# A change to a kernel

A Trainium2 kernel in raw Bass. Each change is traced through the code before it is run; then its result is given, and at the end why.

## The inputs

From the reference program:

~~~python
kernel_name = 'mk_gnn_ffn_d4_gnn_r8_fc1d30'
~~~

The reference program's inputs, by name, type and shape:

~~~text
x: float32 [512, 512]
src: int32 [8704]
dst: int32 [8704]
edge_attr_2: float32 [8704, 2]
edge_weight: float32 [8704]
L0_gnn_Wq: float32 [512, 512]
L0_gnn_bq: float32 [512]
L0_gnn_Wk: float32 [512, 512]
L0_gnn_bk: float32 [512]
L0_gnn_Wv: float32 [512, 512]
L0_gnn_bv: float32 [512]
L0_gnn_Wo: float32 [512, 512]
L0_gnn_bo: float32 [512]
L0_ffn_ln1_g: float32 [512]
L0_ffn_ln1_b: float32 [512]
L0_ffn_Wq: float32 [512, 512]
L0_ffn_bq: float32 [512]
L0_ffn_Wk: float32 [512, 512]
L0_ffn_bk: float32 [512]
L0_ffn_Wv: float32 [512, 512]
L0_ffn_bv: float32 [512]
L0_ffn_Wo: float32 [512, 512]
L0_ffn_bo: float32 [512]
L0_ffn_gate_W: float32 [512, 8]
L0_ffn_gate_b: float32 [8]
L0_ffn_W1: float32 [8, 512, 2048]
L0_ffn_b1: float32 [8, 2048]
L0_ffn_W2: float32 [8, 2048, 512]
L0_ffn_b2: float32 [8, 512]
L1_gnn_Wl: float32 [3, 512, 512]
L1_gnn_bl: float32 [3, 512]
L1_gnn_Wr: float32 [3, 512, 512]
L1_gnn_br: float32 [3, 512]
L1_gnn_We: float32 [3, 2, 512]
L1_gnn_att: float32 [3, 512]
L1_gnn_b_out: float32 [3, 512]
L1_gnn_gamma: float32 [3, 512]
L1_gnn_beta: float32 [3, 512]
L1_ffn_ln_g: float32 [512]
L1_ffn_ln_b: float32 [512]
L1_ffn_attn_w: float32 [512, 512]
L1_ffn_attn_b: float32 [512]
L1_ffn_gate_w: float32 [8, 512]
L1_ffn_fc1_w: float32 [8, 2048, 512]
L1_ffn_fc1_b: float32 [8, 2048]
L1_ffn_fc2_w: float32 [8, 512, 2048]
L1_ffn_fc2_b: float32 [8, 512]
L1_ffn_next_w: float32 [512, 512]
L1_ffn_next_b: float32 [512]
L2_gnn_weight: float32 [512, 512]
L2_gnn_bias: float32 [512]
L2_ffn_gate_w: float32 [512, 16]
L2_ffn_w1: float32 [16, 512, 256]
L2_ffn_b1: float32 [16, 256]
L2_ffn_w2: float32 [16, 256, 512]
L2_ffn_b2: float32 [16, 512]
L2_ffn_sw1: float32 [512, 256]
L2_ffn_sb1: float32 [256]
L2_ffn_sw2: float32 [256, 512]
L2_ffn_sb2: float32 [512]
L3_gnn_gate_W: float32 [512, 4]
L3_gnn_gate_b: float32 [4]
L3_gnn_Wl: float32 [4, 2, 512, 512]
L3_gnn_bl: float32 [4, 2, 512]
L3_gnn_Wr: float32 [4, 2, 512, 512]
L3_ffn_router_w: float32 [8, 512]
L3_ffn_w_gate: float32 [8, 512, 1024]
L3_ffn_w_up: float32 [8, 512, 1024]
L3_ffn_w_down: float32 [8, 1024, 512]
~~~

## The kernel

This version passes the check below. Parts that the changes do not touch are left out, as marked.

~~~python
from contextlib import ExitStack
import concourse.bass as bass
import numpy as np
from concourse import mybir
F32 = mybir.dt.float32
F16 = mybir.dt.float16
BF16 = mybir.dt.bfloat16
I32 = mybir.dt.int32
U32 = mybir.dt.uint32
ALU = mybir.AluOpType
ACT = mybir.ActivationFunctionType
AX = mybir.AxisListType
P = 128
N = 512
D = 512
# ... lines 16 to 19 left out
EA = EB + T
# ... lines 21 to 27 left out
DEEP = 8
FAR_AHEAD = 16
QUAD = 4
LAG = QUAD + 1
# ... lines 32 to 34 left out
        self.sem, self.base = sem, 0
    def at(self, n):
        return self.base + n
# ... lines 38 to 49 left out
def later(step, first):
    return not isinstance(step, int) or step >= first
# ... lines 52 to 55 left out
def sb(c, k, name, shape, dt=F32):
    k.uid += 1
    return c.enter_context(k.nc.sbuf_tensor(f"{name}_{k.uid}", shape, dt))
# ... lines 59 to 61 left out
def constants(k, edges):
    with k.nc.Block() as block:
        @block.gpsimd
        def _(gp):
            ch = Chain(gp, k.pool_step)
            gp.iota(k.ramp_i[:], pattern=[[1, N]], base=0, channel_multiplier=0)
            gp.iota(k.node_i[:], pattern=[[P, T]], base=0, channel_multiplier=1).then_inc(k.ready.sem, 1)
# ... lines 69 to 97 left out
class EdgeSort:
# ... lines 99 to 111 left out
        self.junk, self.starts = sb(c, k, "junk", [P, ET]), sb(c, k, "starts", [P, ET])
        self.slot_f, self.own = sb(c, k, "slot_f", [P, ET]), sb(c, k, "own", [P, EA])
    def vector(self, v):
# ... lines 115 to 131 left out
        for b in range(T):
            last = v.tensor_scalar(self.junk[:], self.starts[:], n_b[:, b:b + 1], None, ALU.is_lt, ALU.add,
                                   accum_out=tiles[:, b:b + 1])
# ... lines 135 to 169 left out
    def pool(self, gp, n):
        k = self.k
        if self.sent == 0:
            gp.wait_ge(k.counted.sem, k.counted.at(2))
# ... lines 174 to 203 left out
def adjacency(k, edges):
    nc = k.nc
    with ExitStack() as c:
# ... lines 207 to 258 left out
        with nc.Block() as block:
            @block.scalar
            def _(a):
                for t in range(T):
                    a.activation(k.C[:, t, :], k.ps[:, t, :], ACT.Copy).then_inc(k.copied.sem, 1)
# ... lines 264 to 363 left out
def attention(k, w, mask, base, out):
    nc = k.nc
    with ExitStack() as c:
# ... lines 367 to 408 left out
        with nc.Block() as block:
            @block.tensor
            def _(pe):
# ... lines 412 to 418 left out
                def weigh(h):
                    lo, f = (h % 2) * HD, h // 2
                    pe.wait_ge(k.probs.sem, k.probs.at(h + 1))
                    for m in range(T):
                        if h or m >= 2:
                            n = T * h + m - 2
                            q = k.turned[m % 2]
                            pe.wait_ge(q.sem, q.at(n // 2 + 1))
                        for t in range(T):
                            i = pe.transpose(k.ps[:, 4 + m % 2, t * P:(t + 1) * P],
                                             E[h % 2][:, t, m * P:(m + 1) * P], k.ident[:])
# ... lines 430 to 432 left out
                    for m in range(T):
                        q = k.turned[m % 2]
# ... lines 435 to 437 left out
                    i.then_inc(k.av.sem, 1)
# ... lines 439 to 447 left out
            def _(v):
                ch = Chain(v, k.dve_step)
                def maxima(h):
# ... lines 451 to 460 left out
                    v.tensor_scalar(mx[:, s, :], mx[:, s, :], -1.0, None, ALU.mult).then_inc(k.maxed.sem, 1)
                def norm(h):
# ... lines 463 to 469 left out
                    last.then_inc(k.probs.sem, 1)
                def turn(h):
                    for m in (1, 3):
                        v.wait_ge(k.tp.sem, k.tp.at(T * h + m + 1))
                        if h:
                            v.wait_ge(k.av.sem, k.av.at(h))
                        v.tensor_copy(PT[:, m, :], k.ps[:, 5, :]).then_inc(k.turned[1].sem, 1)
# ... lines 477 to 487 left out
            def _(a):
                for h in range(HEADS):
                    s = h % 2
                    a.wait_ge(k.maxed.sem, k.maxed.at(h + 1))
                    for t in range(T):
                        i = a.activation(E[s][:, t, :], E[s][:, t, :], ACT.Exp, bias=mx[:, s, t:t + 1],
                                         accum_out=den[:, s, t:t + 1])
                    i.then_inc(k.exped.sem, 1)
                    for m in (0, 2):
                        a.wait_ge(k.tp.sem, k.tp.at(T * h + m + 1))
                        if h:
                            a.wait_ge(k.av.sem, k.av.at(h))
                        a.activation(PT[:, m, :], k.ps[:, 4, :], ACT.Copy).then_inc(k.turned[0].sem, 1)
                    if h % 2:
                        a.wait_ge(k.av.sem, k.av.at(h + 1))
                        a.activation(OT[:, h // 2, :], k.ps[:, 6 + (h // 2) % 2, :],
                                     ACT.Copy).then_inc(k.heads.sem, 1)
        done((k.mm, T * HEADS + 1), (k.ready, T * HEADS), (k.maxed, HEADS), (k.exped, HEADS), (k.probs, HEADS),
             (k.tp, T * HEADS), (k.turned[0], 2 * HEADS), (k.turned[1], 2 * HEADS), (k.av, HEADS),
             (k.heads, HEADS // 2), (k.slot[3], 16))
def routing(k, c, cols, gate, bias, width, how, choices):
# ... lines 509 to 515 left out
    at = sb(c, k, "at", [P, T, 8], U32)
# ... lines 517 to 519 left out
    with nc.Block() as block:
# ... lines 521 to 534 left out
        def _(v):
            ch = Chain(v, k.dve_step)
# ... lines 537 to 593 left out
def dispatch(k, c, masks, choices, granules, rows, spread):
# ... lines 595 to 605 left out
    with nc.Block() as block:
        @block.vector
        def _(v):
            ch = Chain(v, k.dve_step)
# ... lines 610 to 648 left out
        def _(gp):
            gp.wait_ge(k.copied.sem, k.copied.at(1))
            for q in range(choices):
                for t in range(T):
                    gp.indirect_dma_start(spread, bass.IndirectOffsetOnAxis(ap=slot[:, t, q:q + 1].bitcast(U32), axis=0),
                                          rows[:, t, :], None).then_inc(k.gathered.sem, 16)
            gp.wait_ge(k.gathered.sem, k.gathered.at(16 * T * choices))
    done((k.ready, 1), (k.mm, 1), (k.copied, 1), (k.gathered, 16 * T * choices))
    return slot, own_i
def experts(k, c, granules, own, spread, result, w, hidden, gated, beside=None):
# ... lines 659 to 663 left out
    W1 = [[sb(c, k, "w1", [P, T, hidden]) for _ in range(ins)] for _ in range(2)]
# ... lines 665 to 687 left out
    with nc.Block() as block:
        @block.sync
        def _(sp):
            used = used_granules(sp)
            def loads(g, u, j):
                e = sp.value_load(own[0:1, bass.ds(g, 1)], min_val=0, max_val=EXPERTS - 1)
                src = ((w["Wg"], w["Wu"]) if gated else (w["W1"],))
                if later(g, 2):
                    sp.wait_ge(k.heads.sem, k.heads.at(-1) + g)
                sp.dma_start(tok[u][:], spread[bass.ds(g * P, P), :]).then_inc(first[u].sem, 16)
                if not gated:
                    sp.dma_start(b1[u][:], w["b1"][bass.ds(e, 1)].rearrange("a p m -> p (a m)")
                                 ).then_inc(first[u].sem, 16)
                for at, ticker in ((0, first[u]), (half, second[u])):
                    for q in range(ins):
                        sp.dma_start(W1[u][q][:, :, at:at + half], src[q][bass.ds(e, 1)].rearrange(
                            "a (k p) n -> p (a k) n", p=P)[:, :, at:at + half]).then_inc(ticker.sem, 16)
                sp.dma_start(W2[u][:], (w["Wd"] if gated else w["W2"])[bass.ds(e, 1)].rearrange(
                    "a (k p) n -> p (a k) n", p=P)).then_inc(third[u].sem, 16)
                if not gated:
                    sp.dma_start(b2[u][:], w["b2"][bass.ds(e, 1), :].to_broadcast([P, D])
                                 ).then_inc(third[u].sem, 16)
            def step(g, u, j):
                if not later(g, least):
# ... lines 712 to 723 left out
        def _(pe):
            used = used_granules(pe)
            def products(g, u, j):
                pe.wait_ge(first[u].sem, first[u].at(n_first) + j * n_first)
                for f in range(T):
                    m = pe.transpose(k.ps[:, 0, f * P:(f + 1) * P], tok[u][:, f * P:(f + 1) * P], k.ident[:])
                m.then_inc(k.tp.sem, 1)
                pe.wait_ge(k.turned[0].sem, k.turned[0].at(1) + g)
                for q in range(QT_):
                    if q == QT_ // 2:
                        pe.wait_ge(second[u].sem, second[u].at(n_second) + j * n_second)
                    for i in range(ins):
# ... lines 736 to 739 left out
                        for s in range(T):
                            for f in range(T):
                                m = pe.matmul(k.ps[:, b, s * P:(s + 1) * P],
                                              W1[u][i][:, f, (q * T + s) * P:(q * T + s + 1) * P],
                                              tokT[:, f, :], start=(f == 0), stop=(f == T - 1))
                    m.then_inc(k.mm.sem, 1)
                if beside is not None and not later(g, 1):
                    beside.tensor(pe)
                pe.wait_ge(third[u].sem, third[u].at(n_third) + j * n_third)
                if later(g, 2):
# ... lines 750 to 755 left out
            def step(g, u, j):
                if not later(g, least):
# ... lines 758 to 767 left out
        def _(a):
            used = used_granules(a)
            signal = k.exped if gated else k.copied
            def hidden_tiles(g, u, j):
                if later(g, 1):
                    a.wait_ge(k.out.sem, k.out.at(0) + g)
                for q in range(QT_):
                    a.wait_ge(k.mm.sem, k.mm.at(q + 1) + g * QT_)
                    if gated:
                        if q or later(g, 1):
# ... lines 778 to 784 left out
            def step(g, u, j):
                if not later(g, least):
# ... lines 787 to 794 left out
        def _(v):
            used = used_granules(v)
            def rows_of_granule(g, u, j):
                v.wait_ge(k.tp.sem, k.tp.at(1) + g)
                if later(g, 1):
                    v.wait_ge(k.mm.sem, k.mm.at(0) + g * QT_)
                v.tensor_copy(tokT[:].rearrange("p k n -> p (k n)"), k.ps[:, 0, :]).then_inc(k.turned[0].sem, 1)
                if gated:
                    if later(g, 1):
# ... lines 804 to 808 left out
                if beside is not None and not later(g, 1):
                    beside.vector(v)
                v.wait_ge(k.out.sem, k.out.at(1) + g)
                if later(g, 2):
# ... lines 813 to 817 left out
            def step(g, u, j):
                if not later(g, least):
# ... lines 820 to 822 left out
                with v.Else():
                    v.wait_ge(k.heads.sem, k.heads.at(0) + g)
                    v.sem_inc(k.turned[0].sem, 1)
# ... lines 826 to 830 left out
        def _(gp):
            def step(g, u, j):
                gp.wait_ge(k.heads.sem, k.heads.at(1) + g)
                gp.dma_start(result[bass.ds(g * P, P), :], y[u][:]).then_inc(k.pool_stored[u].sem, 16)
            for g in range(granules):
                step(g, g % 2, g // 2)
                if beside is not None:
                    beside.pool(gp, -(-ET // (least + 3)))
            for u in range(2):
                gp.wait_ge(k.pool_stored[u].sem, k.pool_stored[u].at(16 * ((granules + 1 - u) // 2)))
    n0, n1 = (granules + 1) // 2, granules // 2
    done(*[(t[u], n * (n0, n1)[u]) for t, n in ((first, n_first), (second, n_second), (third, n_third))
           for u in range(2)],
         (k.tp, granules), (k.turned[0], granules),
         (k.mm, QT_ * granules), (k.copied, QT_ * granules), (k.out, granules), (k.heads, granules),
         (k.pool_stored[0], 16 * n0), (k.pool_stored[1], 16 * n1), (k.exped, QT_ * granules if gated else 0))
def combine(k, c, slot, wt, choices, result):
    with k.nc.Block() as block:
        back = [sb(c, k, "back", [P, T, D]) for _ in range(choices)]
        @block.gpsimd
        def _(gp):
            for q in range(choices):
                for t in range(T):
                    gp.indirect_dma_start(back[q][:, t, :], None, result,
                                          bass.IndirectOffsetOnAxis(ap=slot[:, t, q:q + 1].bitcast(U32), axis=0)
                                          ).then_inc(k.gathered.sem, 16)
        @block.vector
        def _(v):
            ch = Chain(v, k.dve_step)
# ... lines 860 to 877 left out
def gat_setup(k, c, edges):
# ... lines 879 to 886 left out
    with ExitStack() as c2:
# ... lines 888 to 893 left out
        with nc.Block() as block:
# ... lines 895 to 902 left out
            def _(gp):
                gp.memset(k.we[:], 0.0).then_inc(k.ready.sem, 1)
                gp.memset(k.eaT[:], 0.0).then_inc(k.maxed.sem, 1)
            @block.vector
            def _(v):
                ch = Chain(v, k.dve_step)
# ... lines 909 to 912 left out
                last.then_inc(k.probs.sem, 1)
                with v.Fori(0, EA // 4) as j:
                    for u in range(4):
                        i = j * 4 + u
                        m = v.tensor_scalar(oh[:, bass.ds(i, 1), :].rearrange("p a n -> p (a n)"), k.ramp[:, 0:P],
                                            k.dst_f[:, bass.ds(i, 1)], None, ALU.is_equal)
# ... lines 919 to 929 left out
            def _(pe):
                pe.wait_ge(k.probs.sem, k.probs.at(1))
                for q in range(EA // 4):
                    if q >= 2:
                        pe.wait_ge(k.turned[0].sem, k.turned[0].at(q - 1))
                        pe.wait_ge(k.turned[1].sem, k.turned[1].at(q - 1))
# ... lines 936 to 943 left out
            def _(a):
                a.wait_ge(k.maxed.sem, k.maxed.at(1))
                for q in range(EA // 4):
                    a.wait_ge(k.mm.sem, k.mm.at(q + 1))
                    a.activation(k.eaT[0:12, q * G4:(q + 1) * G4], k.psb[0:12, q % 2, 0:G4],
                                 ACT.Copy).then_inc(k.turned[0].sem, 1)
                    a.wait_ge(k.tp.sem, k.tp.at(q + 1))
                    a.activation(k.oht[:, q * G4:(q + 1) * G4], k.psb[:, 2 + q % 2, 0:G4],
                                 ACT.Copy).then_inc(k.turned[1].sem, 1)
        done((k.loaded, 16), (k.copied, EA // 4), (k.ready, 2), (k.stored[0], 96), (k.maxed, 1), (k.probs, 1),
             (k.mm, EA // 4), (k.tp, EA // 4), (k.turned[0], EA // 4), (k.turned[1], EA // 4),
# ... lines 955 to 969 left out
def walk_edges(eng, k, step, lag=0, deep=DEEP):
    def own(i, n):
        return None if lag is None else dst_tiles(eng, k, i - lag if later(i, 1) else i, n)
    def at(tiles, u):
        return None if lag is None or u < 0 else tiles[u:]
# ... lines 975 to 987 left out
def gat_layer(k, l, norm_before, rows_in, cols_in):
    nc = k.nc
    W1 = D + 1
    XL, H2, att, b_out, eac, L, sdot, me, M, prod, mc, mrest, mp, hi16, XP, ap = (k.gat[n] for n in (
        "XL", "H2", "att", "b_out", "eac", "L", "sdot", "me", "M", "prod", "mc", "mrest", "mp", "hi16", "XP", "ap"))
    with ExitStack() as c:
        with ExitStack() as c2:
# ... lines 995 to 997 left out
            def weights(sp):
                for dst, src in ((bl[:], bcast(k.i["L1_gnn_bl"][l])), (br[:], bcast(k.i["L1_gnn_br"][l])),
                                 (att[:], bcast(k.i["L1_gnn_att"][l])), (b_out[:], bcast(k.i["L1_gnn_b_out"][l])),
# ... lines 1001 to 1004 left out
                    sp.dma_start(W[j][:], rows_of(m[l])).then_inc(k.slot[j].sem, 16)
            norm_before(weights)
            XR = sb(c2, k, "xr", [P, T, W1])
            wc = sb(c2, k, "wc", [P, 2])
            junk = sb(c2, k, "junk", [P, D])
            with nc.Block() as block:
                @block.sync
                def _(sp):
                    for j, m in enumerate((k.i["L1_gnn_gamma"], k.i["L1_gnn_beta"])):
                        sp.dma_start(k.gat["gb"][j][:], bcast(m[l])).then_inc(k.stored[1].sem, 16)
                    sp.wait_ge(k.probs.sem, k.probs.at(1))
                    sp.dma_start(k.xl_d.rearrange("(k p) n -> p k n", p=P), XL[:]).then_inc(k.stored[0].sem, 16)
                    sp.wait_ge(k.stored[0].sem, k.stored[0].at(16))
                    sp.wait_ge(k.stored[1].sem, k.stored[1].at(32))
                @block.tensor
                def _(pe):
                    for j in range(2):
                        pe.wait_ge(k.slot[j].sem, k.slot[j].at(16))
                        mm_rows(pe, k, 4 * j, cols_in, W[j]).then_inc(k.mm.sem, 1)
                    pe.wait_ge(k.ready.sem, k.ready.at(1))
                    per_edge(pe, k, 0, ap)
                @block.vector
                def _(v):
                    ch = Chain(v, k.dve_step)
                    v.wait_ge(k.loaded.sem, k.loaded.at(96))
                    for q in range(2):
                        ch.link(v.scalar_tensor_tensor(junk[:], web[:, q, :], 0.2, att[:], ALU.mult, ALU.mult,
                                                       accum_out=wc[:, q:q + 1]))
                    ch.link(v.tensor_scalar(eac[:], k.ea[:, :, 0], wc[:, 0:1], None, ALU.mult))
                    v.memset(M[:], -NEG)
                    ch.link(v.scalar_tensor_tensor(eac[:], k.ea[:, :, 1], wc[:, 1:2], eac[:], ALU.mult, ALU.add))
                    for j, (x, b) in enumerate(((XL, bl), (XR, br))):
                        v.wait_ge(k.mm.sem, k.mm.at(j + 1))
                        for t in range(T):
                            last = v.tensor_tensor(x[:, t, 0:D], k.ps[:, 4 * j + t, :], b[:], ALU.add)
                        ch.link(last)
                        for t in range(T):
                            last = v.scalar_tensor_tensor(junk[:], x[:, t, 0:D], 0.2, att[:], ALU.mult, ALU.mult,
                                                          accum_out=x[:, t, D:W1])
                            if t < T - 1:
                                ch.link(last)
                        last.then_inc(k.probs.sem, 1)
                        v.wait_ge(k.probs.sem, k.probs.at(j + 1))
                    split3(v, ch, [ap[:, :, q] for q in range(3)], XR[:, :, D], mrest[:])
                    v.tensor_copy(mrest[:, 0:1], ap[:, 0, 0:1]).then_inc(k.ready.sem, 1)
                    split3(v, ch, [XP[:, q] for q in range(3)], XR[:, :, 0:D], XR[:, :, 0:D])
                    pick_own(v, ch, k, 0, me, prod)
                    ch.link(v.tensor_tensor(eac[:], eac[:], me[:], ALU.add))
                    ch.close()
# ... lines 1054 to 1130 stand in the diff
                        v.wait_ge(k.exped.sem, k.exped.at(1 - LAG) + i)
                        if later(i, LAG + 1):
                            v.wait_ge(k.maxed.sem, k.maxed.at(-LAG) + i)
                        low = M[:, bass.ds(own * P, P)]
# ... lines 1135 to 1163 stand in the diff
            def _(pe):
                for t in range(T):
                    m = pe.transpose(k.ps[:, 0, t * P:(t + 1) * P], M[:, t * P:(t + 1) * P], k.ident[:])
                m.then_inc(k.mm.sem, 1)
                pe.wait_ge(k.ready.sem, k.ready.at(1))
                per_edge(pe, k, 1, mp)
            @block.vector
            def _(v):
                ch = Chain(v, k.dve_step)
                v.wait_ge(k.mm.sem, k.mm.at(1))
                ch.link(v.tensor_reduce(mc[:], k.ps[:, 0, :].rearrange("p (t n) -> p t n", t=T), AX.X, ALU.min))
                split3(v, ch, [mp[:, :, q] for q in range(3)], mc[:], mrest[:])
                v.tensor_copy(mrest[:, 0:1], mc[:, 0:1]).then_inc(k.ready.sem, 1)
                pick_own(v, ch, k, 1, me, prod)
                ch.link(v.tensor_tensor(L[:], L[:], me[:], ALU.add))
                v.tensor_scalar(L[:], L[:], 0.0, None, ALU.min).then_inc(k.ready.sem, 1)
                v.wait_ge(k.copied.sem, k.copied.at(1))
                ch.link(v.tensor_scalar(me[:], me[:], EX_SCALE, None, ALU.mult))
                ch.link(v.tensor_copy(hi16[:], me[:]))
                ch.link(v.tensor_copy(L[:], hi16[:]))
                ch.link(v.tensor_tensor(me[:], me[:], L[:], ALU.subtract))
                ch.close()
            @block.scalar
            def _(a):
                a.wait_ge(k.ready.sem, k.ready.at(2))
                a.activation(me[:], L[:], ACT.Exp).then_inc(k.copied.sem, 1)
        done((k.mm, 1), (k.tp, 2), (k.ready, 2), (k.copied, 1))
        with ExitStack() as c2:
            os_ = [sb(c2, k, "os", [P, N], F16) for _ in range(DEEP)]
            dh = [sb(c2, k, "dh", [P, P], F16) for _ in range(DEEP)]
            dl = [sb(c2, k, "dl", [P, P], F16) for _ in range(DEEP)]
            pen = [sb(c2, k, "pen", [P, P], BF16) for _ in range(DEEP)]
            A, AT = sb(c2, k, "A", [P, T, N]), sb(c2, k, "AT", [P, T, N])
            den = sb(c2, k, "den", [P, T])
            with nc.Block() as block:
                @block.vector
                def _(v):
                    def step(i, u, j, own):
                        if later(i, DEEP):
                            v.wait_ge(k.mm.sem, k.mm.at(1 - DEEP) + i)
                        col = bass.ds(i, 1)
                        v.tensor_scalar(os_[u][:], k.ramp[:], k.src_f[:, col], None, ALU.is_equal)
                        v.tensor_scalar(dl[u][:], k.ramp[:, 0:P], k.dst_f[:, col], me[:, col], ALU.is_equal,
                                        ALU.mult).then_inc(k.ready.sem, 1)
                    walk_edges(v, k, step, None)
                @block.scalar
                def _(a):
                    def pen_of(i, u):
                        if later(i, DEEP):
                            a.wait_ge(k.mm.sem, k.mm.at(1 - DEEP) + i)
                        a.activation(pen[u][:], k.ramp[:, 0:P], ACT.Square, scale=FAR,
                                     bias=k.dst_far[:, bass.ds(i, 1)]).then_inc(k.exped.sem, 1)
                    def half_of(i, u):
                        a.wait_ge(k.exped.sem, k.exped.at(1) + i)
                        a.activation(dh[u][:], pen[u][:], ACT.Relu, scale=-1.0,
                                     bias=L[:, bass.ds(i, 1)]).then_inc(k.copied.sem, 1)
                    def step(i, u, j, own):
                        pen_of(i, u)
                        if later(i, 1):
                            half_of(i - 1, (u - 1) % DEEP)
                    walk_edges(a, k, step, None)
                    half_of(EA - 1, (EA - 1) % DEEP)
                @block.tensor
                def _(pe):
                    clear_banks(pe, k, range(T))
                    def step(i, u, j, own):
                        pe.wait_ge(k.ready.sem, k.ready.at(1) + i)
                        pe.wait_ge(k.copied.sem, k.copied.at(1) + i)
                        for half in (dh, dl):
                            m = pe.matmul(k.ps[:, bass.ds(own[0], 1), :].rearrange("p a n -> p (a n)"), half[u][:],
# ... lines 1234 to 1237 left out
            with nc.Block() as block:
                @block.scalar
                def _(a):
                    for t in range(T):
                        i = a.activation(A[:, t, :], k.ps[:, t, :], ACT.Copy, accum_out=den[:, t:t + 1])
                    i.then_inc(k.copied.sem, 1)
                    for f in (0, 2):
                        a.wait_ge(k.tp.sem, k.tp.at(f + 1))
                        i = a.activation(AT[:, f, :], k.ps[:, f, :], ACT.Copy)
                    i.then_inc(k.copied.sem, 1)
                @block.tensor
                def _(pe):
                    pe.wait_ge(k.copied.sem, k.copied.at(1))
                    for f in range(T):
                        for t in range(T):
                            m = pe.transpose(k.ps[:, f, t * P:(t + 1) * P], A[:, t, f * P:(f + 1) * P], k.ident[:])
# ... lines 1254 to 1262 left out
                def _(v):
                    ch = Chain(v, k.dve_step)
# ... lines 1265 to 1279 left out
def gat(k, edges):
    with ExitStack() as c:
        gat_setup(k, c, edges)
        k.gat = {n: sb(c, k, n, *shape) for n, shape in dict(
            XL=([P, T, D + 1],), H2=([P, T, D],), att=([P, D],), b_out=([P, D],), eac=([P, EA],), L=([P, EA],),
            sdot=([P, EA],), me=([P, EA],), M=([P, N],), prod=([P, EA, 12],), mc=([P, T],), mrest=([P, T],),
            mp=([P, T, 3], BF16), hi16=([P, EA], F16),
            XP=([P, 3, T, D], BF16),
# ... lines 1288 to 1309 left out
def positional_ffn(k):
    nc, i_ = k.nc, k.i
    FF = 2048
# ... lines 1313 to 1318 left out
    with ExitStack() as c:
        XA = sb(c, k, "xa", [P, T, N])
        nb = sb(c, k, "nb", [P, D])
        W1 = [sb(c, k, "w1", [P, T, FF]) for _ in range(2)]
        YT = k.NT
        with ExitStack() as c2:
# ... lines 1325 to 1332 left out
            def weights(sp):
# ... lines 1334 to 1336 left out
                for u in range(2):
                    sp.dma_start(W1[u][:], rows_of(i_["fc1T"][u])).then_inc(k.slot[u].sem, 16)
# ... lines 1339 to 1354 left out
        with ExitStack() as c2:
# ... lines 1356 to 1361 left out
            with nc.Block() as block:
                @block.sync
                def _(sp):
                    for j in range(PAIRS):
                        for u in range(2):
                            if j:
                                sp.wait_ge(k.mm.sem, k.mm.at(T * j))
                                sp.dma_start(W1[u][:], rows_of(i_["fc1T"][2 * j + u])).then_inc(k.slot[u].sem, 16)
# ... lines 1370 to 1376 left out
                def _(gp):
                    for j in range(PAIRS):
                        if j:
                            gp.wait_ge(k.heads.sem, k.heads.at(j))
                        for u in range(2):
                            o = slice(u * SL, (u + 1) * SL)
                            gp.dma_start(b1[o, :], bcast(i_["L1_ffn_fc1_b"][2 * j + u], SL)
                                         ).then_inc(k.gathered.sem, 16)
                            gp.dma_start(b2[o, :], bcast(i_["L1_ffn_fc2_b"][2 * j + u], SL)
                                         ).then_inc(k.gathered.sem, 16)
                @block.tensor
                def _(pe):
                    def turn_y(j):
                        pe.wait_ge(k.heads.sem, k.heads.at(j + 1))
                        if j:
                            pe.wait_ge(k.probs.sem, k.probs.at(j))
                        for f in range(T):
                            m = pe.transpose(k.ps[:, 7, f * P:(f + 1) * P], yb[:, f * P:(f + 1) * P], k.ident[:])
                        m.then_inc(k.av.sem, 1)
                    for j in range(PAIRS):
                        for u in range(2):
                            pe.wait_ge(k.slot[u].sem, k.slot[u].at(16 * (j + 1)))
                        for q in range(T):
                            for f in range(T):
                                for u in range(2):
                                    e = 2 * j + u
                                    m = pe.matmul(k.ps[u * SL:(u + 1) * SL, q, :], XA[:, f, e * SL:(e + 1) * SL],
                                                  W1[u][:, f, q * 512:(q + 1) * 512],
# ... lines 1405 to 1408 left out
                        for q in range(T):
# ... lines 1410 to 1413 left out
                            for s in range(T):
                                m = pe.transpose(k.ps[:, 4 + q % 2, s * P:(s + 1) * P],
                                                 h[:, (T * q + s) * P:(T * q + s + 1) * P], k.ident[:])
# ... lines 1417 to 1437 left out
                def _(v):
                    def spread_y(j):
                        v.wait_ge(k.av.sem, k.av.at(j + 1))
# ... lines 1441 to 1445 left out
                        i.then_inc(k.probs.sem, 1)
# ... lines 1447 to 1459 left out
            done((k.slot[0], 16 * PAIRS), (k.slot[1], 16 * PAIRS), (k.slot[2], 16 * PAIRS), (k.slot[3], 16 * PAIRS),
                 (k.gathered, 64 * PAIRS), (k.mm, T * PAIRS), (k.tp, T * PAIRS), (k.ready, T * PAIRS),
                 (k.copied, T * PAIRS), (k.out, PAIRS), (k.heads, PAIRS), (k.av, PAIRS), (k.probs, PAIRS))
# ... lines 1463 to 1482 left out
def graph_conv(k):
    nc = k.nc
    with ExitStack() as c:
        W, bias = sb(c, k, "w", [P, T, D]), sb(c, k, "bias", [P, D])
        sup = sb(c, k, "sup", [P, T, D])
        AT = sb(c, k, "at", [P, T, N])
# ... lines 1489 to 1497 left out
        with nc.Block() as block:
# ... lines 1499 to 1503 left out
            def _(v):
                ch = Chain(v, k.dve_step)
# ... lines 1506 to 1510 left out
            def _(a):
                a.wait_ge(k.mm.sem, k.mm.at(1))
                for t in range(T):
                    a.activation(sup[:, t, :], k.ps[:, T + t, :], ACT.Copy)
        done((k.mm, 1), (k.loaded, 32))
        with nc.Block() as block:
            @block.vector
            def _(v):
                def step(i, u):
                    if later(i, 4):
                        v.wait_ge(k.mm.sem, k.mm.at(-3) + i)
                    col = bass.ds(i, 1)
# ... lines 1523 to 1533 left out
            def _(pe):
                clear_banks(pe, k, range(T))
                with pe.Fori(0, EB // 4) as j:
                    own = dst_tiles(pe, k, j * 4)
                    for u in range(4):
                        i, b = j * 4 + u, own[u]
                        pe.wait_ge(k.ready.sem, k.ready.at(1) + i)
                        for q in range(3):
                            m = pe.matmul(k.ps[:, bass.ds(b, 1), :].rearrange("p a n -> p (a n)"), dw[u][q][:],
# ... lines 1543 to 1545 left out
        with nc.Block() as block:
            @block.scalar
            def _(a):
                for t in range(T):
                    m = a.activation(AT[:, t, :], k.ps[:, t, :], ACT.Copy)
# ... lines 1551 to 1556 left out
            def _(v):
                ch = Chain(v, k.dve_step)
# ... lines 1559 to 1566 left out
def expert_choice_ffn(k):
    nc, i_ = k.nc, k.i
    E, CAP, FF = 16, 32, 256
    HT = FF // P
    GE = P // CAP
    with ExitStack() as c:
# ... lines 1573 to 1578 left out
        val, at = sb(c, k, "val", [E, CAP]), sb(c, k, "at", [E, CAP], U32)
# ... lines 1580 to 1596 left out
        with nc.Block() as block:
            @block.tensor
            def _(pe):
# ... lines 1600 to 1610 left out
                for t in range(T):
                    m = pe.transpose(k.ps[0:E, 6, t * P:(t + 1) * P], lg[:, t, :], k.ident[:])
                m.then_inc(k.mm.sem, 1)
            @block.vector
            def _(v):
                ch = Chain(v, k.dve_step)
# ... lines 1617 to 1660 left out
            def _(gp):
                gp.wait_ge(k.loaded.sem, k.loaded.at(64))
                gp.wait_ge(k.stored[0].sem, k.stored[0].at(16))
                for t in range(T):
                    gp.indirect_dma_start(tok[:, t, :], None, k.rows_d,
                                          bass.IndirectOffsetOnAxis(ap=at_c[:, t:t + 1].bitcast(U32), axis=0)
                                          ).then_inc(k.gathered.sem, 16)
                gp.wait_ge(k.gathered.sem, k.gathered.at(16 * T))
        done((k.mm, 3), (k.ready, 3), (k.copied, 1), (k.loaded, 64), (k.gathered, 16 * T), (k.stored[0], 16))
        def turn(src, dst):
            with nc.Block() as block:
                @block.tensor
                def _(pe):
                    for f in range(T):
                        for t in range(T):
                            m = pe.transpose(k.ps[:, f, t * P:(t + 1) * P], src[:, t, f * P:(f + 1) * P], k.ident[:])
# ... lines 1677 to 1683 left out
                def _(a):
                    for f in (1, 3):
                        a.wait_ge(k.mm.sem, k.mm.at(f + 1))
                        a.activation(dst[:, f, :], k.ps[:, f, :], ACT.Copy)
            done((k.mm, T))
        turn(tok, tokT)
        with ExitStack() as c2:
            W1 = [sb(c2, k, "w1", [P, GE * T, FF]) for _ in range(2)]
# ... lines 1692 to 1695 left out
            with nc.Block() as block:
                @block.sync
                def _(sp):
                    for g in range(GROUPS):
# ... lines 1700 to 1702 left out
                        sp.dma_start(W1[g % 2][:], i_["L2_ffn_w1"][e].rearrange("e (k p) n -> p (e k) n", p=P)
# ... lines 1704 to 1709 left out
                def _(pe):
                    def first(g):
# ... lines 1712 to 1714 left out
                        for q in range(GE):
                            e = g * GE + q
                            for f in range(T):
                                m = pe.matmul(k.ps[q * CAP:(q + 1) * CAP, g % 2, 0:FF],
                                              tokT[:, f, e * CAP:(e + 1) * CAP], W1[g % 2][:, q * T + f, :],
                                              start=(f == 0), stop=(f == T - 1))
                        m.then_inc(k.mm.sem, 1)
                    def second(g):
                        pe.wait_ge(k.exped.sem, k.exped.at(g + 1))
                        for s in range(HT):
                            m = pe.transpose(k.ps[:, 2 + g % 2, s * P:(s + 1) * P], h[g % 2][:, s * P:(s + 1) * P],
                                             k.ident[:])
                        m.then_inc(k.tp.sem, 1)
                        pe.wait_ge(k.turned[0].sem, k.turned[0].at(g + 1))
# ... lines 1729 to 1756 left out
                def _(a):
                    for g in range(GROUPS):
# ... lines 1759 to 1763 left out
                        a.activation(hT[g % 2][:].rearrange("p s n -> p (s n)"), k.ps[:, 2 + g % 2, 0:HT * P],
                                     ACT.Copy).then_inc(k.turned[0].sem, 1)
            done((k.mm, GROUPS), (k.ready, GROUPS), (k.exped, GROUPS), (k.tp, GROUPS), (k.turned[0], GROUPS),
                 (k.out, GROUPS), (k.heads, GROUPS), *[(k.slot[u], 16 * GROUPS // 2) for u in range(4)])
        with nc.Block() as block:
# ... lines 1769 to 1779 left out
            def _(v):
                ch = Chain(v, k.dve_step)
# ... lines 1782 to 1789 left out
def sage(k):
    nc, i_ = k.nc, k.i
    E = 4
    with ExitStack() as c:
# ... lines 1794 to 1800 left out
        def weights(sp, e, u):
            for q, m in enumerate((i_["L3_gnn_Wl"], i_["L3_gnn_Wr"])):
                for l in range(2):
                    sp.dma_start(W[u][2 * l + q][:], m[bass.ds(e, 1), l].rearrange(
                        "a (k p) n -> p (a k) n", p=P)).then_inc(k.slot[u].sem, 16)
            sp.dma_start(b0[u][:], i_["sage_b0"][bass.ds(e, 1)].rearrange("a p m -> p (a m)")
                         ).then_inc(k.slot[u].sem, 16)
            sp.dma_start(b1[u][:], i_["sage_b1"][bass.ds(e, 1), :].to_broadcast([P, D])
                         ).then_inc(k.slot[u].sem, 16)
        with nc.Block() as block:
# ... lines 1811 to 1818 left out
            def _(a):
                a.wait_ge(k.mm.sem, k.mm.at(1))
                for t in range(T):
                    a.activation(A0[:, t, :], k.ps[:, t, :], ACT.Copy)
            @block.vector
            def _(v):
                ch = Chain(v, k.dve_step)
# ... lines 1826 to 1898 left out
def program(nc, i, y):
    with ExitStack() as c:
        k = Kernel(nc, i)
        (k.loaded, k.mm, k.ready, k.copied, k.maxed, k.exped, k.probs, k.tp, k.av, k.heads, k.out, k.gathered,
         k.dve_step, k.pool_step) = [Ticker(c.enter_context(nc.semaphore(n))) for n in (
# ... lines 1904 to 1906 left out
        k.pool_slot = [Ticker(c.enter_context(nc.semaphore(f"pool_slot{j}"))) for j in range(FAR_AHEAD)]
        k.pool_stored = [Ticker(c.enter_context(nc.semaphore(f"pool_stored{j}"))) for j in range(2)]
        k.turned = [Ticker(c.enter_context(nc.semaphore(f"turned{j}"))) for j in range(2)]
# ... lines 1910 to 1912 left out
        k.ps = c.enter_context(nc.psum_tensor("ps", [P, 8, 512], F32))
        k.psb = k.ps[:].bitcast(BF16)
        k.X, k.N, k.NT, k.Cn = [sb(c, k, n, [P, T, D]) for n in ("X", "N", "NT", "Cn")]
        k.ident, k.ones, k.before = [sb(c, k, n, [P, P]) for n in ("ident", "ones", "before")]
# ... lines 1917 to 1920 left out
        k.src_i, k.own = sb(c, k, "src_i", [P, EA], I32), sb(c, k, "own", [P, EA], I32)
# ... lines 1922 to 1927 left out
        k.xl_d = nc.dram_tensor("xl_d", (N, D + 1), F32).ap()
# ... lines 1929 to 1973 left out
def kernel(**inputs):
# ... lines 1975 to 1979 left out
    def turned(w):
# ... lines 1981 to 2001 left out
~~~

## The check

Each version is built for the chip and then run in the instruction-level simulator with its race detector on. The run must end, and the outputs must be finite and agree with the reference within bounds. A version can fail by a data race, a semaphore race, a deadlock, NaN or inf, wrong values, a read of memory that it has not written, or a refusal by the build. The simulator fills memory that was never written with NaN and refuses most reads of bytes that still belong to an earlier tile.

## Change 1, to the kernel above

~~~diff
--- before.py
+++ after.py
@@ -1054,77 +1054,64 @@
             done((k.loaded, 96), (k.slot[0], 16), (k.slot[1], 16), (k.stored[0], 16), (k.stored[1], 32), (k.mm, 2), (k.probs, 2),
                  (k.ready, 1), (k.tp, 2))
         with ExitStack() as c2:
-            G = sb(c2, k, "g", [P, FAR_AHEAD, W1])
-            r = [sb(c2, k, "r", [P, D]) for _ in range(DEEP)]
+            r = sb(c2, k, "r", [P, FAR_AHEAD, W1])
             pen = [sb(c2, k, "pen", [P, P], BF16) for _ in range(FAR_AHEAD)]
             junk = [sb(c2, k, "junk", [P, D]) for _ in range(2)]
             att8 = sb(c2, k, "att8", [P, D])
-            part = sb(c2, k, "part", [P, QUAD])
             with nc.Block() as block:
                 @block.gpsimd
                 def _(gp):
                     for i in range(EA):
-                        if i >= FAR_AHEAD:
-                            gp.wait_ge(k.mm.sem, k.mm.at(i - FAR_AHEAD + 1))
-                            gp.wait_ge(k.probs.sem, k.probs.at((i - FAR_AHEAD) // QUAD + 1))
-                        gp.indirect_dma_start(G[:, i % FAR_AHEAD, :], None, k.xl_d,
-                                              bass.IndirectOffsetOnAxis(ap=k.src_i[:, i:i + 1].bitcast(U32), axis=0)
-                                              ).then_inc(k.pool_slot[i % FAR_AHEAD].sem, 16)
+                        gp.wait_ge(k.copied.sem, k.copied.at(i + 1))
+                        gp.wait_ge(k.av.sem, k.av.at(i // QUAD + 1))
+                        gp.indirect_dma_start(r[:, i % FAR_AHEAD, :], None, k.xl_d,
+                                              bass.IndirectOffsetOnAxis(ap=k.src_i[:, i:i + 1].bitcast(U32), axis=0),
+                                              compute_op=ALU.add).then_inc(k.pool_slot[i % FAR_AHEAD].sem, 16)
                 @block.tensor
                 def _(pe):
                     def step(i, u, j, own):
                         b = u % DEEP
                         if later(i, DEEP):
-                            reader = k.turned[0] if u % 2 else k.copied
-                            pe.wait_ge(reader.sem, reader.at(u // 2 + 1 - DEEP // 2) + j * (FAR_AHEAD // 2))
+                            pe.wait_ge(k.copied.sem, k.copied.at(1 - DEEP) + i)
                         pe.matmul(k.ps[:, b, :], k.eaT[:, bass.ds(i * P, P)], k.we[:, l, :],
                                   start=True, stop=False)
                         for q in range(3):
                             m = pe.matmul(k.ps[:, b, :], k.oht[:, bass.ds(i * P, P)],
                                           XP[:, q, bass.ds(own[0], 1), :].rearrange("p a n -> p (a n)"),
-                                          start=False, stop=(q == 2 and u % 2 == 1))
-                        if u % 2 == 0:
-                            pe.wait_ge(k.pool_slot[u].sem, k.pool_slot[u].at(16) + j * 16)
-                            m = pe.matmul(k.ps[:, b, :], k.ident[:], G[:, u, 0:D], start=False, stop=True)
+                                          start=False, stop=(q == 2))
                         m.then_inc(k.mm.sem, 1)
                     walk_edges(pe, k, step, deep=FAR_AHEAD)
                 @block.scalar
                 def _(a):
                     def step(i, u, j, own):
                         if later(i, FAR_AHEAD):
+                            a.wait_ge(k.dve_step.sem, k.dve_step.at(2 - FAR_AHEAD) + i)
+                        a.wait_ge(k.mm.sem, k.mm.at(1) + i)
+                        a.activation(r[:, u, 0:D], k.ps[:, u % DEEP, :], ACT.Copy).then_inc(k.copied.sem, 1)
+                        if later(i, FAR_AHEAD):
                             a.wait_ge(k.maxed.sem, k.maxed.at(1 - FAR_AHEAD) + i)
                         a.activation(pen[u][:], k.ramp[:, 0:P], ACT.Square, scale=FAR,
                                      bias=k.dst_far[:, bass.ds(i, 1)]).then_inc(k.exped.sem, 1)
-                        if u % 2 == 0:
-                            a.wait_ge(k.mm.sem, k.mm.at(1) + i)
-                            if later(i, DEEP):
-                                a.wait_ge(k.dve_step.sem, k.dve_step.at(2 - DEEP) + i)
-                            a.activation(r[u % DEEP][:], k.ps[:, u % DEEP, :], ACT.Relu, scale=0.8
-                                         ).then_inc(k.copied.sem, 1)
                     walk_edges(a, k, step, None, deep=FAR_AHEAD)
                 @block.vector
                 def _(v):
                     ch = Chain(v, k.dve_step)
+                    def edge_term(i, s):
+                        v.tensor_copy(r[:, s:s + QUAD, D], eac[:, bass.ds(i, QUAD)]).then_inc(k.av.sem, 1)
+                    for s in range(0, FAR_AHEAD, QUAD):
+                        edge_term(s, s)
                     ch.link(v.tensor_scalar(att8[:], att[:], 0.8, None, ALU.mult))
                     def dot(i, u, j):
-                        if u % 2:
-                            v.wait_ge(k.turned[0].sem, k.turned[0].at(u // 2 + 1) + j * (FAR_AHEAD // 2))
-                            m = v.scalar_tensor_tensor(junk[u % 2][:], r[u % DEEP][:], 0.0, att8[:], ALU.max, ALU.mult,
-                                                       accum_out=sdot[:, bass.ds(i, 1)])
-                        else:
-                            v.wait_ge(k.copied.sem, k.copied.at(u // 2 + 1) + j * (FAR_AHEAD // 2))
-                            m = v.scalar_tensor_tensor(junk[u % 2][:], r[u % DEEP][:], 1.0, att[:], ALU.mult, ALU.mult,
-                                                       accum_out=sdot[:, bass.ds(i, 1)])
-                        m.then_inc(k.dve_step.sem, 1)
-                    def linear(i, u):
+                        if later(i, 2):
+                            v.wait_ge(k.dve_step.sem, k.dve_step.at(0) + i)
+                        v.wait_ge(k.pool_slot[u].sem, k.pool_slot[u].at(16) + j * 16)
+                        v.scalar_tensor_tensor(junk[u % 2][:], r[:, u, 0:D], 0.0, att8[:], ALU.max, ALU.mult,
+                                               accum_out=sdot[:, bass.ds(i, 1)]).then_inc(k.dve_step.sem, 1)
+                    def logits(i, u, j):
                         s = (u - QUAD) % FAR_AHEAD
-                        v.tensor_tensor(part[:], G[:, s:s + QUAD, D], eac[:, bass.ds(i - QUAD, QUAD)], ALU.add
-                                        ).then_inc(k.av.sem, 1)
-                    def logits(i, u, j):
                         v.wait_ge(k.dve_step.sem, k.dve_step.at(1) + i)
-                        v.wait_ge(k.av.sem, k.av.at(u // QUAD) + j * (FAR_AHEAD // QUAD))
-                        v.tensor_tensor(L[:, bass.ds(i - QUAD, QUAD)], part[:], sdot[:, bass.ds(i - QUAD, QUAD)], ALU.add
-                                        ).then_inc(k.probs.sem, 1)
+                        v.tensor_tensor(L[:, bass.ds(i - QUAD, QUAD)], r[:, s:s + QUAD, D],
+                                        sdot[:, bass.ds(i - QUAD, QUAD)], ALU.add).then_inc(k.probs.sem, 1)
                     def lowest(i, u, j, own):
                         s = u - LAG
                         v.wait_ge(k.probs.sem, k.probs.at(s // QUAD + 1) + j * (FAR_AHEAD // QUAD))
@@ -1135,29 +1122,22 @@
                         v.scalar_tensor_tensor(low, pen[s % FAR_AHEAD][:], L[:, bass.ds(i - LAG, 1)], low,
                                                ALU.subtract, ALU.min).then_inc(k.maxed.sem, 1)
                     def step(i, u, j, own):
-                        if u % 2:
-                            v.wait_ge(k.mm.sem, k.mm.at(1) + i)
-                            v.wait_ge(k.pool_slot[u].sem, k.pool_slot[u].at(16) + j * 16)
-                            v.tensor_tensor(r[u % DEEP][:], k.ps[:, u % DEEP, :], G[:, u, 0:D], ALU.add
-                                            ).then_inc(k.turned[0].sem, 1)
-                        quad = u % QUAD == 0 and later(i, 1)
-                        if quad:
-                            linear(i, u)
                         if later(i, LAG):
                             lowest(i, u, j, own[0])
+                            if u % QUAD == 1 and (i < EA - FAR_AHEAD + LAG if isinstance(i, int) else True):
+                                edge_term(i - LAG + FAR_AHEAD, (u - LAG) % FAR_AHEAD)
                         dot(i, u, j)
-                        if quad:
+                        if u % QUAD == 0 and later(i, 1):
                             logits(i, u, j)
                     own = walk_edges(v, k, step, LAG, deep=FAR_AHEAD)
                     j, u = EA // FAR_AHEAD, EA % FAR_AHEAD
-                    linear(EA, u)
                     lowest(EA, u, j, own[-LAG])
                     logits(EA, u, j)
                     for n in range(1, LAG):
                         lowest(EA + n, u + n, j, own[n - LAG])
                     ch.close(EA + 1)
             done(*[(k.pool_slot[u], 16 * ((EA - u + FAR_AHEAD - 1) // FAR_AHEAD)) for u in range(FAR_AHEAD)],
-                 (k.mm, EA), (k.copied, EA // 2), (k.probs, EA // QUAD), (k.turned[0], EA // 2), (k.maxed, EA),
+                 (k.mm, EA), (k.copied, EA), (k.probs, EA // QUAD), (k.maxed, EA),
                  (k.exped, EA), (k.av, EA // QUAD))
         with nc.Block() as block:
             @block.tensor
~~~

### Trace

1. Hunk by hunk.
- Allocation: `G` and the eight `r` tiles become one `r = sb(c2, k, "r", [P, FAR_AHEAD, W1])`; `part` goes.
- Pool: the gather now waits on `copied` and `av` and adds into `r[:, i % FAR_AHEAD, :]` with `compute_op=ALU.add`.
- PE: the identity matmul on `G` goes; every bank wait is now on `copied`.
- ScalarE: every edge copies its bank into `r[:, u, 0:D]`; the `pen` write follows.
- VectorE: `edge_term` fills column D of four slots and bumps `av`; `dot` reads `r` after `pool_slot`; `logits` reads column D; `linear` goes.
- `done`: `copied` becomes EA, `turned[0]` is dropped.

2. Space. `G` held 16*513*4 = 32832 bytes per partition, and the new `r` holds the same. Eight tiles of 2048 bytes and `part` are freed, so use falls.

3. Is the accumulating gather legal, and are its bytes written first? It is issued from gpsimd, which is SWDGE; the Trainium skill's DMA page ties accumulate during DMA to that path and names indirect accumulates too. Source and destination are fp32, 513 elements per partition. The add reads columns 0..511, written by the ScalarE copy, and column 512, written by `edge_term`. For i=0 the waits are `copied` >= 1 and `av` >= 1, so both pieces are complete.

4. The same page warns that an accumulate loses another write to the same bytes in between. Each of sixteen gathers in flight has its own slot and own `pool_slot` semaphore. The next writer of slot 0, columns 0:D, is the copy of edge 16, which waits `dve_step.at(2 - FAR_AHEAD) + i` = 2. The chain link for `att8` gives 1 and `dot(0)` gives 2; `dot(0)` itself waited `pool_slot[0]` >= 16. A middle edge, i=20, waits 6, which is `dot(4)`. The gather has landed and been read before the overwrite.

5. Column D refill. At i=5, `lowest` has s=0 and waits `probs` >= 1, which is the completion of `logits` at step 4, the reader of slots 0..3. Then `edge_term(16, 0)` writes those slots from eac[16:20] and makes `av` 5. Gather 16 waits 16//4+1 = 5. At i=17, u=1, j=1: s=-4, s//4+1 = 0, plus 4 gives `probs` >= 4, the quad 12..15; the slot is (1-5)%16 = 12 and the source eac[28:32]. The mapping agrees across the wrap.

6. Does `logits` read column D before the gather lands? At step 4 it waits `dve_step` >= 5, which is `dot(3)`; VectorE had passed the waits on `pool_slot[0]` to `pool_slot[3]` by then. The same wait covers the `accum_out` values in `sdot`. At the end, `logits(EA, ...)` waits EA+1, the last `dot`.

7. `junk[u % 2]` is rewritten every second edge: `dot(i)` waits `dve_step` >= i, which is `dot(i-2)`. This covers the write-after-write now that the older waits are gone. `att8` passes through `ch.link` before its first use, as before.

8. PSUM. PE at edge 8 waits `copied.at(1 - DEEP) + i` = 1, the copy out of bank 0. ScalarE alone reads these banks now, after `mm` >= i+1, so a bank is never shared by a live write and read. `start=True` opens each group and `q == 2` closes it; only one group is open in a bank.

9. `pen`: ScalarE waits `maxed` >= i-15, the `lowest` of edge i-16; `exped` is still one increment per edge.

10. Deadlock? Trip 16: the copy needs `dot(0)`; `dot(0)` needs gather 0; that needs copy 0 and the first `edge_term`, which has no wait. Gather 16 needs `av` 5 from step 5, whose `lowest` needs `logits` at step 4 and `exped` of edge 0. VectorE reaches step 5 after gathers 0..4, long before edge 16. No cycle; PE leads by at most eight copies.

11. Count of `av`: four terms at the start, then i=5, 9, ... while i < EA-11, which is EA/4-4 terms, total EA/4, matching `(k.av, EA // QUAD)`. Under a runtime index the guard is simply `True`. Would a runtime trip reach i >= EA-11? That would read past `eac` and overcount `av`. The rest of `walk_edges` and the value of EA are left out, so this stays open; the integer branch shows tail steps traced with Python integers, where the guard cuts in.

12. Values. `r` is eaT*we + XR + XL, the sum formed earlier through the identity matmul or `tensor_tensor`. `max(r,0)*0.8*att` equals the old relu scaled by 0.8. Column D is XL's term plus `eac`, as `part` was. `tensor_copy` has [P,4] on both sides.

13. Weighing. Each buffer has an ordering wait: the riskiest new access is the read-modify-write gather into `r`, closed by the `copied` and `av` waits before it and the `pool_slot` wait in `dot` after it. The remaining doubt is where the runtime loop ends relative to the last refill. No printed line shows a fault, so a pass is expected.

Verdict before the run: it passes the check (chance of passing: 77 in 100).

### Result

The version passed the check. It also gave the right result on a Trainium2 chip.

## Why change 1 passed

A near version failed with a data race:

~~~text
RaceCondition: Single-core race (core 0)
WRITE(junk_202) without proper synchronization with prior op WRITE(junk_202) which is DVE instruction #829, but this WRITE is only synchronized with DVE instructions through #828.
[cut]
~~~

From that version to this one:

~~~diff
--- before.py
+++ after.py
@@ -1103,8 +1103,10 @@
                     ch.link(v.tensor_scalar(att8[:], att[:], 0.8, None, ALU.mult))
                     def dot(i, u, j):
+                        if later(i, 2):
+                            v.wait_ge(k.dve_step.sem, k.dve_step.at(0) + i)
                         v.wait_ge(k.pool_slot[u].sem, k.pool_slot[u].at(16) + j * 16)
                         v.scalar_tensor_tensor(junk[u % 2][:], r[:, u, 0:D], 0.0, att8[:], ALU.max, ALU.mult,
                                                accum_out=sdot[:, bass.ds(i, 1)]).then_inc(k.dve_step.sem, 1)
-                    def logits(i, u, j, more):
+                    def logits(i, u, j):
                         s = (u - QUAD) % FAR_AHEAD
                         v.wait_ge(k.dve_step.sem, k.dve_step.at(1) + i)
@@ -1127,9 +1129,9 @@
                         dot(i, u, j)
                         if u % QUAD == 0 and later(i, 1):
-                            logits(i, u, j, True)
+                            logits(i, u, j)
                     own = walk_edges(v, k, step, LAG, deep=FAR_AHEAD)
                     j, u = EA // FAR_AHEAD, EA % FAR_AHEAD
                     lowest(EA, u, j, own[-LAG])
-                    logits(EA, u, j, False)
+                    logits(EA, u, j)
                     for n in range(1, LAG):
                         lowest(EA + n, u + n, j, own[n - LAG])
~~~

The place that could break most easily is `junk[u % 2]`, rewritten by every second `dot`. What keeps it right is `v.wait_ge(k.dve_step.sem, k.dve_step.at(0) + i)`. The `att8` link brings `dve_step` to 1 and `dot(0)` to 2, so `dot(i)` starts after `dot(i-2)` has completed.

The near version lacks this wait. Its message is a WRITE of `junk_202` against an earlier WRITE, #829, synchronized only through #828: likely `dot(2)` against `dot(0)`, with #828 the `att8` multiply. The pair is not named. Later steps were covered anyway: at i=5 `lowest` waits on the `logits` issued after `dot(4)`, and from i=6 its `maxed` wait reaches past `dot(i-2)`. Only i=2, 3 and 4 were exposed.

The older kernel was protected by the odd edges' wait on `turned[0]`, raised by a VectorE add issued after `dot(i-2)`; this change removed it. The other hunk only drops an argument.

The rule comes from the message: two VectorE writes of the same bytes of one buffer need a wait or an explicit drain between them. The Trainium skill's VectorE page measures stale same-engine reads after writes, not this write-after-write.

The accumulating gather is ordered by `copied` and `av` before it and `pool_slot` after it.

The trace in hindsight. Step 7 decided it: `dot(i)` waits `dve_step` >= i, which is `dot(i-2)`. The near version's message is about exactly that wait. The step mentions "the older waits" without naming the `turned[0]` wait on odd edges.

Recounted: edge 16's copy waits 2 and edge 20's waits 6; gather 16 needs `av` 5 and gather 28 needs 8; the refills number EA/4-4 when EA is a multiple of 4.

Step 11 left open where the runtime trips of `walk_edges` end, because those lines are left out. The pass shows no overrun or overcount. Step 3's legality of the accumulating indirect gather is settled by the build and by the chip's right result.

To carry over. When a change removes waits on an engine's own earlier results, check each scratch buffer that the engine rewrites in rotation, above all in the first trips, where `later(...)` guards skip the waits that cover the steady state.
